# A change to a kernel

A Trainium2 kernel in raw Bass. Each change is traced through the code before it is run; then its result is given, and at the end why.

## The inputs

From the reference program:

~~~python
kernel_name = 'mk_conv_seq_d2_conv_nhwc256_4ca787'
~~~

The reference program's inputs, by name, type and shape:

~~~text
x: float32 [4, 64, 256, 256]
L0_conv_z: float32 [1, 256, 33]
L0_conv_Xw1: float32 [33, 64]
L0_conv_Xb1: float32 [64]
L0_conv_Xw2: float32 [64, 64]
L0_conv_Xb2: float32 [64]
L0_conv_Xw3: float32 [64, 64]
L0_conv_Xb3: float32 [64]
L0_conv_Xwo: float32 [64, 64]
L0_conv_Xfreq: float32 [1, 64]
L0_conv_Yw1: float32 [33, 64]
L0_conv_Yb1: float32 [64]
L0_conv_Yw2: float32 [64, 64]
L0_conv_Yb2: float32 [64]
L0_conv_Yw3: float32 [64, 64]
L0_conv_Yb3: float32 [64]
L0_conv_Ywo: float32 [64, 64]
L0_conv_Yfreq: float32 [1, 64]
L0_conv_bias: float32 [64]
L1_conv_weights: float32 [64, 256, 256]
L1_conv_gamma: float32 [64]
L1_conv_beta: float32 [64]
~~~

## The kernel

This version passes the check below. Parts that the changes do not touch are left out, as marked.

~~~python
import math
from contextlib import ExitStack
import concourse.bass as bass
import numpy as np
from concourse import mybir
F32 = mybir.dt.float32
F32R = mybir.dt.float32r
ALU = mybir.AluOpType
ACT = mybir.ActivationFunctionType
P = 128
BLOCKS = 2
SIDE = P * BLOCKS
# ... lines 13 to 16 left out
COL_ZT, COL_W1 = 0, SIDE
# ... lines 18 to 22 left out
ROUND_MAGIC = 1.5 * 2.0 ** 23
TWO_PI_BELOW = float(np.nextafter(np.float32(2.0 * math.pi), np.float32(0.0)))
WARM_FIRST, WARM_LAYER, WARM_TOEPLITZ = 4, 2, 24
# ... lines 26 to 35 stand in the diff
    def __init__(self, body, place):
        self.body, self.place = body, place
    def static(self):
        return isinstance(self.body, int)
    def number(self, offset=0):
        return self.body * UNROLL + (self.place + offset)
    def channel(self, offset=0):
        return self.body * (UNROLL // 2) + (self.place // 2 + offset)
    def trail(self, lag):
        return Step(self.body, self.place - lag)
    def first_of_channel(self):
        return self.place % 2 == 0
    def half(self):
        return self.place % 2
    def slot(self, n):
        return self.place % n
    def ring(self, n):
        return self.place // 2 % n
    def turns_gone(self, n):
        return self.body * (UNROLL // (2 * n)) + self.place // 2 // n
    def turn(self, n):
        return self.body * (UNROLL // (2 * n)) + (self.place // 2 // n + 1)
def run_steps(engine, pairs, fill, last_lag, stage):
    for s in range(fill):
        stage(Step(s // UNROLL, s % UNROLL))
    with engine.Fori(fill // UNROLL, pairs // UNROLL) as body:
        for place in range(UNROLL):
            stage(Step(body, place))
    for s in range(pairs, pairs + last_lag + 1):
        stage(Step(s // UNROLL, s % UNROLL))
def build(nc, x, xt, wt, params, out):
    CH, IMGS = xt.shape[0], xt.shape[2]
    PAIR = IMGS // 2
    PAIRS = CH * 2
    assert IMGS == 4 and PAIRS % UNROLL == 0
    GROUPS = IMGS * BLOCKS
    XR = 4
    NPARAM = params.shape[1]
    def active(st):
        return not st.static() or 0 <= st.number() < PAIRS
    def starts(st):
        return st.first_of_channel() and active(st)
    def ending(st, count):
        return st.static() and PAIRS - count <= st.number() < PAIRS
    def last_pair(st):
# ... lines 81 to 92 stand in the diff
    def wait_chan(eng, sem, st, offset):
        if not st.static() or st.channel(offset) > 0:
            eng.wait_ge(sem, st.channel(offset))
    with ExitStack() as ctx:
        def sb(name, shape, dt=F32):
            return ctx.enter_context(nc.sbuf_tensor(name, shape, dt))
        def ps(name, shape):
            return ctx.enter_context(nc.psum_tensor(name, shape, F32))
        def sem(name):
            return ctx.enter_context(nc.semaphore(name))
        pad_dram = nc.dram_tensor("filters_padded", [2, CH, PAD], F32, kind="Internal")
        own_dram = nc.dram_tensor("partition_moments", [XR, 2 * P], F32, kind="Internal")
        par = sb("par", [P, NPARAM])
# ... lines 106 to 110 left out
        xt_sb = sb("xt_sb", [P, XR, IMGS, BLOCKS, SIDE])
        x_sb = sb("x_sb", [P, 4, BLOCKS, PAIR, SIDE])
        xh = sb("xh", [P, 4, PAIR, SIDE], F32R)
        xl = sb("xl", [P, 4, PAIR, SIDE], F32R)
        toep_whole = sb("toep_whole", [P, XR, 2, SIDE])
        toep = sb("toep", [P, 2, 2, 2, SIDE], F32R)
        uh = sb("uh", [P, 2, BLOCKS, PAIR, SIDE], F32R)
        ul = sb("ul", [P, 2, BLOCKS, PAIR, SIDE], F32R)
        z_sb = sb("z_sb", [P, XR, 2, BLOCKS, PAIR, SIDE])
        out_sb = sb("out_sb", [P, 4, BLOCKS, PAIR, SIDE])
        zh = sb("zh", [P, 2, BLOCKS, PAIR, SIDE], F32R)
        zl = sb("zl", [P, 2, BLOCKS, PAIR, SIDE], F32R)
        w_sb = sb("w_sb", [P, 2, BLOCKS, SIDE])
        wh = sb("wh", [P, 2, BLOCKS, SIDE], F32R)
        wl = sb("wl", [P, 2, BLOCKS, SIDE], F32R)
# ... lines 126 to 128 left out
        own = sb("own", [P, XR, 2])
        everyone = sb("everyone", [P, 2, 2 * P + 2])
# ... lines 131 to 139 left out
        gain = sb("gain", [P, XR, 1])
        offset = sb("offset", [P, XR, 1])
        shift = sb("shift", [P, XR, GROUPS])
        early = [z_sb[:, i].rearrange("p c k b w -> p (c k b w)") for i in range(XR)]
# ... lines 144 to 153 stand in the diff
        const_ready = sem("const_ready")
        layer_done = sem("layer_done")
        reduced = sem("reduced")
# ... lines 157 to 161 left out
        xt_landed = [sem(f"xt_landed{i}") for i in range(XR)]
        x_landed = [sem(f"x_landed{i}") for i in range(4)]
# ... lines 164 to 171 stand in the diff
        xl_ready = sem("xl_ready")
        wh_ready = sem("wh_ready")
        wl_ready = sem("wl_ready")
        u_done = sem("u_done")
        uh_ready = sem("uh_ready")
        ul_ready = sem("ul_ready")
        y_done = sem("y_done")
        z_ready = sem("z_ready")
        zh_ready = sem("zh_ready")
        zl_ready = sem("zl_ready")
        c_done = sem("c_done")
        c_half_done = sem("c_half_done")
        bn_ready = sem("bn_ready")
        red_ready = sem("red_ready")
        shifted = sem("shifted")
        mean_in = sem("mean_in")
        averaged = sem("averaged")
        neg_mean_ready = sem("neg_mean_ready")
        gathered = sem("gathered")
        spread = [sem(f"spread{i}") for i in range(2)]
# ... lines 192 to 200 left out
        shift_ready = sem("shift_ready")
        norm_done = sem("norm_done")
# ... lines 203 to 205 left out
        stored = [sem(f"stored{i}") for i in range(4)]
# ... lines 207 to 216 left out
        def chan_value(kind, st):
            return par[:, bass.ds(st.channel(COL_CHAN + kind * CH), 1)]
        def z_parts(zs):
            if last_pair(zs):
# ... lines 221 to 227 stand in the diff
            for start, end, landed in ((0, COL_W2, first_landed), (COL_W2, COL_DECAY, weights_landed),
                                       (COL_DECAY, NPARAM, rest_landed)):
                sp.dma_start(par[:, start:end], params[:, start:end]).then_inc(landed, 16)
            def load_xt(m, slot):
                sp.dma_start(xt_sb[:, slot, :, :, :].rearrange("p b k h -> p (b k h)"),
                             xt[m, :, :, :, :].rearrange("p b k h -> p (b k h)"))\
                    .then_inc(xt_landed[slot], 16)
            def load_x(m, h, slot):
                sp.dma_start(x_sb[:, slot, :, :, :].rearrange("p k b w -> p (k b w)"),
                             x[m, :, h, :, :, :].rearrange("p k b w -> p (k b w)"))\
                    .then_inc(x_landed[slot], 16)
            def load_w(m, slot):
                sp.dma_start(w_sb[:, slot, :, :].rearrange("p k w -> p (k w)"),
                             wt[m, :, :, :].rearrange("p k w -> p (k w)"))\
                    .then_inc(w_landed[slot], 16)
# ... lines 243 to 257 left out
            def stage(st):
                done = st.trail(LAG_STORE)
                if active(done):
                    m, h = done.channel(), done.half()
                    normed = z_sb[:, done.ring(XR), h] if ending(done, 4) else out_sb[:, done.slot(4)]
                    if ending(done, 2):
                        for k in range(BLOCKS - h):
                            sp.wait_ge(last_done, BLOCKS * h + k + 1)
# ... lines 266 to 268 left out
                    else:
                        wait(sp, norm_done, done, 1)
                        sp.dma_start(out[m, :, h, :, :, :].rearrange("p k b w -> p (k b w)"),
                                     normed.rearrange("p k b w -> p (k b w)"))\
# ... lines 273 to 279 stand in the diff
                    wait_chan(sp, wl_ready, ws, -1)
                    load_w(ws.channel(), ws.ring(2))
                xs = st.trail(LAG_LOAD_X)
                if active(xs):
                    wait(sp, z_ready, xs, -3)
                    load_x(xs.channel(), xs.half(), xs.slot(4))
                ts = st.trail(LAG_LOAD_XT)
                if starts(ts) and not (ts.static() and ts.channel() < 2):
                    wait(sp, u_done, ts, -2 * XR + 2)
                    load_xt(ts.channel(), ts.ring(XR))
            run_steps(sp, PAIRS, 2 * UNROLL, LAG_STORE, stage)
            for i in range(4):
                sp.wait_ge(stored[i], 16 * (CH // 2 - i // 2))
            sp.wait_ge(last_stored, 16 * 3)
        @block.gpsimd
        def _(pool):
            nc.gpsimd.memset(filt[:, 0:P], 0.0).then_inc(const_ready, 1)
# ... lines 297 to 300 left out
            def shift_means(ms):
                r = ms.ring(XR)
                wait(pool, red_ready, ms, 2)
                wait(pool, bn_ready, ms, 2)
                means = stat[:, r].rearrange("p g (b s) -> p (g b) s", b=PAIR)[:, :, 1]
                nc.gpsimd.tensor_tensor(means, means, red[:, r], ALU.add).then_inc(shifted, 1)
            def inverse_deviation(vs):
                r = vs.ring(XR)
                wait_chan(pool, veps_ready, vs, 1)
                nc.gpsimd.tensor_tensor(rstd[:, r], veps[:, r], minus_half[:, :], ALU.pow).then_inc(rstd_ready, 1)
            def late_gain_and_offset(vs):
                r, m = vs.ring(XR), vs.channel()
                turn = m - (CH - 3) + 1
                pool.wait_ge(rstd_ready, m + 1)
                nc.gpsimd.tensor_tensor(gain[:, r], rstd[:, r], chan_column(1, m), ALU.mult).then_inc(late_gain, 1)
                pool.wait_ge(late_gain, turn)
                pool.wait_ge(neg_mean_ready, m + 1)
                nc.gpsimd.tensor_tensor(offset[:, r], neg_mean[:, r], gain[:, r], ALU.mult).then_inc(late_scaled, 1)
# ... lines 319 to 375 stand in the diff
            inverse_deviation(Step(0, PAIRS - 2))
        @block.scalar
        def _(act):
            act.wait_ge(const_ready, 4)
            nc.scalar.activation(sine_loaded[:, :], minus_half[:, :], ACT.Sin)
            for layer in range(3):
# ... lines 382 to 388 stand in the diff
                    act.wait_ge(reduced, 5 * layer + 4 + 2 * i)
                    nc.scalar.activation(hid[:, half], part[:, half], ACT.Sin, scale=TWO_PI_BELOW)\
                        .then_inc(hid_ready, 1)
            def round_u(us):
                if active(us):
                    wait(act, u_done, us, 1)
# ... lines 395 to 480 stand in the diff
                rows = z_sb[:, r, 1, k, b]
                g = (BLOCKS + k) * PAIR + b
                return nc.scalar.activation(rows, rows, ACT.Identity, bias=shift[:, r, g:g + 1], scale=gain[:, r])
# ... lines 484 to 486 left out
            nc.scalar.dma_start(out[CH - 1, :, 1, 1, :, :].rearrange("p b w -> p (b w)"),
                                z_sb[:, r, 1, 1].rearrange("p b w -> p (b w)")).then_inc(last_stored_act, 16)
            act.wait_ge(last_stored_act, 16)
        @block.tensor
        def _(pe):
            def mm(o, a, b, start, stop):
                return nc.tensor.matmul(o, a, b, start=start, stop=stop)
            def keep_warm(count):
                for _ in range(count):
                    mm(ps_c[:, 0], ones[:, :], ones[:, :].unsqueeze(1).broadcast_to([P, SIDE * PAIR // P, P]), True, True)
            pe.wait_ge(const_ready, 4)
# ... lines 498 to 517 stand in the diff
                for a in range(BLOCKS):
                    for h in range(a + 1):
                        cols = slice(P * (a - h), P * (a - h + 1))
                        t_h, t_l = toep[:, t, 0, 0, cols], toep[:, t, 0, 1, cols]
                        mm(ps_z[:, a], t_h, uh[:, s, h], h == 0, False)
                        mm(ps_z[:, a], t_h, ul[:, s, h], False, False)
                        last = mm(ps_z[:, a], t_l, uh[:, s, h], False, h == a)
                last.then_inc(y_done, 1)
            def product_c(cs, bank, blocks=range(BLOCKS), between=None):
                wait_chan(pe, wl_ready, cs, 1)
                wait(pe, zl_ready, cs, 1)
                w = cs.ring(2)
                high, low = z_parts(cs)
                for a in blocks:
                    for k in range(BLOCKS):
# ... lines 533 to 535 left out
                        last = mm(bank[:, a], w_l, high[:, k], False, k == BLOCKS - 1)
                        if between is not None and k == 0:
                            between(CH - 2)
                if BLOCKS - 1 in blocks:
# ... lines 540 to 584 stand in the diff
                pe.wait_ge(mean_in, m + 1)
                mm(ps_avg[:, 0, 2 * (m % 2):2 * (m % 2) + 2], ones[:, :].bitcast(F32), own[:, m % XR], True, True).then_inc(averaged, 1)
            def average_last():
                pe.wait_ge(mean_in, CH)
# ... lines 589 to 591 left out
                mm(ps_avg[:, 0, 2:4], ones[:, :].bitcast(F32), own[:, (CH - 1) % XR], True, True).then_inc(averaged, 1)
            def average_moment(m):
                pe.wait_ge(moment_in, m - (CH - 2) + 1)
# ... lines 595 to 607 stand in the diff
        def _(dve):
            dve.wait_ge(first_landed, 16)
            nc.vector.tensor_scalar(freq_turns[:, :], par[:, COL_FREQ:COL_FREQ + 1], 1.0 / (2.0 * math.pi),
                                    None, ALU.mult).then_inc(reduced, 1)
            dve.wait_ge(reduced, 1)
            nc.vector.tensor_scalar(bias_turns[:, :], par[:, COL_BIAS:COL_BIAS + 3], freq_turns[:, 0:1],
# ... lines 614 to 620 stand in the diff
                    if i == 0:
                        dve.wait_ge(reduced, 5 * layer + 2)
                    else:
                        dve.wait_ge(second_arg, layer + 1)
                    nc.vector.tensor_scalar(turns[:, half], arg[:, half], ROUND_MAGIC, ROUND_MAGIC,
                                            ALU.add, ALU.subtract).then_inc(reduced, 1)
# ... lines 627 to 629 left out
                    nc.vector.tensor_tensor(part[:, half], arg[:, half], turns[:, half], ALU.subtract)\
                        .then_inc(reduced, 1)
            dve.wait_ge(rest_landed, 16)
# ... lines 633 to 639 stand in the diff
                e, r = vs.ring(2), vs.ring(XR)
                dve.wait_ge(spread[e], vs.turn(2) * 16)
                everyones = everyone[:, e].rearrange("p (n two) -> p two n", two=2)
# ... lines 643 to 645 left out
                wait_chan(dve, mean_stat_ready, vs, 1)
                nc.vector.memset(spacer[:, :], 0.0)
                nc.vector.bn_aggr(mean_var[:, e], mean_stat[:, e]).then_inc(totals_ready, 1)
                wait_chan(dve, totals_ready, vs, 1)
                wait_chan(dve, var_sum_ready, vs, 1)
# ... lines 651 to 654 left out
            def gain_and_offset(vs):
                r = vs.ring(XR)
                wait_chan(dve, neg_mean_ready, vs, 1)
                wait_chan(dve, rstd_ready, vs, 1)
                nc.vector.tensor_scalar(gain[:, r], rstd[:, r], chan_value(1, vs), None, ALU.mult)\
                    .then_inc(gain_ready, 1)
                wait_chan(dve, gain_ready, vs, 1)
                nc.vector.tensor_scalar(offset[:, r], neg_mean[:, r], gain[:, r], chan_value(2, vs),
                                        ALU.mult, ALU.add).then_inc(offset_ready, 1)
            def mean_of_partition(ms):
                r = ms.ring(XR)
                wait_chan(dve, shifted, ms, 1)
                nc.vector.memset(spacer[:, :], 0.0)
                nc.vector.bn_aggr(own[:, r], stat[:, r].rearrange("p g s -> p (g s)"))\
                    .then_inc(mean_in, 1)
            def whole_z(zs):
                r, h = zs.ring(XR), zs.half()
                dve.wait_ge(x_landed[zs.slot(4)], zs.turn(2) * 16)
                wait(dve, norm_done, zs, 1 - 2 * XR)
                wait(dve, y_done, zs, 1)
                nc.vector.scalar_tensor_tensor(
                    out=z_sb[:, r, h].rearrange("p k b w -> p (k b w)"),
                    in0=x_sb[:, zs.slot(4)].rearrange("p k b w -> p (k b w)"),
                    scalar=chan_value(0, zs), in1=ps_z[:, :, :, :].rearrange("p k b w -> p (k b w)"),
                    op0=ALU.mult, op1=ALU.add).then_inc(z_ready, 1)
            def reduce_block(cs, bank, k, b):
                r, h = cs.ring(XR), cs.half()
                g = (h * BLOCKS + k) * PAIR + b
                return nc.vector.tensor_tensor_reduce(
                    products[:, cs.slot(2), k, b], z_sb[:, r, h, k, b], bank[:, k, b],
                    1.0 / math.sqrt(SIDE), 0.0, ALU.mult, ALU.add, red[:, r, g:g + 1])
            def reduce_rows(cs, bank):
                wait(dve, c_done, cs, 1)
                for k in range(BLOCKS):
                    for b in range(PAIR):
                        last = reduce_block(cs, bank, k, b)
                last.then_inc(red_ready, 1)
            def statistics(zs):
                wait(dve, z_ready, zs, 1)
                r, h = zs.ring(XR), zs.half()
                for k in range(BLOCKS):
# ... lines 696 to 729 stand in the diff
            def deviation_of_means(vs):
                r, e = vs.ring(XR), vs.ring(2)
# ... lines 732 to 743 left out
            def whole_variance(vs, count):
                r, e = vs.ring(XR), vs.ring(2)
                dve.wait_ge(averaged, count)
                dve.wait_ge(var_sum_ready, vs.channel(1))
                nc.vector.tensor_scalar(veps[:, r], ps_avg[:, 1, e:e + 1], var_sum[:, e], None, ALU.add)\
                    .then_inc(veps_ready, 1)
            def norm_rows(vs, h, k, b):
                r, g = vs.ring(XR), (h * BLOCKS + k) * PAIR + b
                rows = z_sb[:, r, h, k, b]
                return nc.vector.tensor_scalar(rows, rows, gain[:, r], shift[:, r, g:g + 1], ALU.mult, ALU.add)
# ... lines 754 to 760 stand in the diff
            for k, b in ((0, 0), (0, 1), (1, 0)):
                reduce_block(end[1], ps_c, k, b)
            deviation_of_means(before)
            mean_and_variance(before)
            reduce_block(end[1], ps_c, 1, 1).then_inc(red_ready, 1)
# ... lines 766 to 775 stand in the diff
            dve.wait_ge(red_ready, PAIRS - 1)
            dve.wait_ge(bn_ready, PAIRS)
            means = stat[:, r].rearrange("p g (b s) -> p (g b) s", b=PAIR)[:, :, 1]
# ... lines 779 to 781 left out
            nc.vector.bn_aggr(own[:, r], stat[:, r].rearrange("p g s -> p (g s)")).then_inc(mean_in, 1)
# ... lines 783 to 824 left out
    for col, name in ((COL_W2, "w2"), (COL_W3, "w3"), (COL_WO, "wo")):
# ... lines 826 to 843 left out
~~~

## The check

Each version is built for the chip and then run in the instruction-level simulator with its race detector on. The run must end, and the outputs must be finite and agree with the reference within bounds. A version can fail by a data race, a semaphore race, a deadlock, NaN or inf, wrong values, a read of memory that it has not written, or a refusal by the build. The simulator fills memory that was never written with NaN and refuses most reads of bytes that still belong to an earlier tile.

## Change 1, to the kernel above

~~~diff
--- before.py
+++ after.py
@@ -26,10 +26,9 @@
 UNROLL = 8
 LOAD_AHEAD = 4
 LAG_T = 1
-LAG_W, LAG_U, LAG_Z, LAG_RED = 2, 2, 3, 4
-LAG_MEAN = 6
-LAG_SPREAD, LAG_TOTAL, LAG_POWER, LAG_NORM = 7, 8, 9, 10
-LAG_LOAD_XT, LAG_LOAD_T, LAG_LOAD_W, LAG_LOAD_X = 1, 3, 3, 5
+LAG_W, LAG_U, LAG_Z, LAG_PARTS, LAG_RED = 3, 2, 3, 4, 5
+LAG_MEAN, LAG_GATHER, LAG_SPREAD, LAG_TOTAL, LAG_NORM = 6, 7, 8, 10, 11
+LAG_LOAD_XT, LAG_LOAD_T, LAG_LOAD_W, LAG_LOAD_X = 1, 2, 5, 5
 LAG_STORE = LOAD_AHEAD + LAG_NORM + 1
 END_STEPS = 1
 class Step:
@@ -81,12 +80,8 @@
         return st.static() and st.number() == PAIRS - 1
     def first_channel(st):
         return st.static() and st.channel() == 0
-    def toeplitz_step(st):
-        if st.static() and 2 <= st.number() <= 3:
-            return st.trail(0 if st.number() == 2 else LAG_T + 1)
-        return st.trail(LAG_T)
-    def second_pair(st):
-        return st.static() and st.number() == 1
+    def late(st):
+        return st.static() and st.number() >= PAIRS
     def wait(eng, sem, st, offset):
         if not st.static() or st.number(offset) > 0:
             eng.wait_ge(sem, st.number(offset))
@@ -144,10 +139,10 @@
         filt = early[2][:, 0:PAD]
         arg, turns, part, hid = (early[3][:, i * SIDE:(i + 1) * SIDE] for i in range(4))
         HALVES = [slice(P * i, P * (i + 1)) for i in range(2)]
-        ps_u = ps("ps_u", [P, BLOCKS, PAIR, SIDE])
+        ps_u = ps("ps_u", [P, 2, BLOCKS, PAIR, SIDE])
         ps_z = ps("ps_z", [P, BLOCKS, PAIR, SIDE])
         ps_c = ps("ps_c", [P, BLOCKS, PAIR, SIDE])
-        ps_avg = ps("ps_avg", [P, 2, SIDE * PAIR])
+        ps_avg = ps_u[:, 1].rearrange("p k b w -> p k (b w)")
         first_landed = sem("first_landed")
         weights_landed = sem("weights_landed")
         rest_landed = sem("rest_landed")
@@ -164,8 +159,8 @@
         t_landed = [sem(f"t_landed{i}") for i in range(XR)]
         w_landed = [sem(f"w_landed{i}") for i in range(2)]
         first_s_landed = sem("first_s_landed")
-        first_sh_ready = sem("first_sh_ready")
-        first_sl_ready = sem("first_sl_ready")
+        th_right_ready = sem("th_right_ready")
+        tl_right_ready = sem("tl_right_ready")
         th_ready = sem("th_ready")
         tl_ready = sem("tl_ready")
         xh_ready = sem("xh_ready")
@@ -221,7 +216,7 @@
                 return uh[:, 0], ul[:, 0]
             return zh[:, zs.slot(2)], zl[:, zs.slot(2)]
         def u_bank(us):
-            return ps_c if second_pair(us) else ps_u
+            return ps_u[:, us.slot(2)]
         block = ctx.enter_context(nc.Block())
         @block.sync
         def _(sp):
@@ -273,7 +268,7 @@
                             .then_inc(stored[done.slot(4)], 16)
                 ts = st.trail(LAG_LOAD_T)
                 if starts(ts) and not first_channel(ts):
-                    wait(sp, u_done, ts, -2 * XR + 2)
+                    wait(sp, y_done, ts, -2 * XR + 1)
                     load_toeplitz(ts.channel(), ts.ring(XR))
                 ws = st.trail(LAG_LOAD_W)
                 if starts(ws) and not (ws.static() and ws.channel() < 1):
@@ -319,57 +314,67 @@
                 pool.wait_ge(late_scaled, turn)
                 nc.gpsimd.tensor_tensor(offset[:, r], offset[:, r], chan_column(2, m), ALU.add)\
                     .then_inc(late_offset, 1)
-            def stage(st):
-                ms = st.trail(LAG_MEAN)
-                if starts(ms) and not ending(ms, 4):
-                    shift_means(ms)
-                def low_toeplitz(ts, parts):
-                    t = ts.ring(2)
-                    wait_chan(pool, th_ready, ts, 1)
-                    nc.gpsimd.tensor_tensor(toep[:, t, parts, 1], toep_whole[:, ts.ring(XR), parts],
-                                            toep[:, t, parts, 0].bitcast(F32), ALU.subtract)\
-                        .then_inc(tl_ready, 1)
-                ts = toeplitz_step(st)
-                if starts(ts):
-                    if first_channel(ts):
-                        pool.wait_ge(first_sh_ready, 1)
-                        nc.gpsimd.tensor_tensor(toep[:, 0, 1, 1], toep_whole[:, 0, 1],
-                                                toep[:, 0, 1, 0].bitcast(F32), ALU.subtract)\
-                            .then_inc(first_sl_ready, 1)
-                    elif ts.static() and ts.channel() == 1:
-                        pass
-                    else:
-                        low_toeplitz(ts, slice(0, 2))
-                if active(st):
-                    wait(pool, xh_ready, st, 1)
-                    r, h = st.ring(XR), st.half()
-                    nc.gpsimd.tensor_tensor(xl[:, st.slot(4)], xt_sb[:, r, PAIR * h:PAIR * (h + 1), 0],
-                                            xh[:, st.slot(4)].bitcast(F32), ALU.subtract)\
-                        .then_inc(xl_ready, 1)
-                if starts(ts) and first_channel(ts):
-                    low_toeplitz(ts, slice(0, 1))
-                elif starts(ts) and ts.static() and ts.channel() == 1:
-                    low_toeplitz(ts, slice(0, 2))
-                ws = st.trail(LAG_W)
-                if starts(ws):
-                    r = ws.ring(2)
-                    wait_chan(pool, wh_ready, ws, 1)
-                    nc.gpsimd.tensor_tensor(wl[:, r], w_sb[:, r], wh[:, r].bitcast(F32),
-                                            ALU.subtract).then_inc(wl_ready, 1)
-                vs = st.trail(LAG_POWER)
-                if starts(vs) and not ending(vs, 6):
-                    inverse_deviation(vs)
+            def low_toeplitz(ts, part, high, low):
+                t = ts.ring(2)
+                wait_chan(pool, high, ts, 1)
+                nc.gpsimd.tensor_tensor(toep[:, t, part, 1], toep_whole[:, ts.ring(XR), part],
+                                        toep[:, t, part, 0].bitcast(F32), ALU.subtract).then_inc(low, 1)
+            def low_x(xs):
+                wait(pool, xh_ready, xs, 1)
+                r, h = xs.ring(XR), xs.half()
+                nc.gpsimd.tensor_tensor(xl[:, xs.slot(4)], xt_sb[:, r, PAIR * h:PAIR * (h + 1), 0],
+                                        xh[:, xs.slot(4)].bitcast(F32), ALU.subtract).then_inc(xl_ready, 1)
+            def low_z(zs):
+                wait(pool, zh_ready, zs, 1)
+                r, h = zs.ring(XR), zs.half()
+                high, low = z_parts(zs)
+                nc.gpsimd.tensor_tensor(low, z_sb[:, r, h], high.bitcast(F32), ALU.subtract)\
+                    .then_inc(zl_ready, 1)
+            def low_w(ws):
+                r = ws.ring(2)
+                wait_chan(pool, wh_ready, ws, 1)
+                nc.gpsimd.tensor_tensor(wl[:, r], w_sb[:, r], wh[:, r].bitcast(F32),
+                                        ALU.subtract).then_inc(wl_ready, 1)
+            def late_stage(st):
+                if st.number() == PAIRS:
+                    low_z(Step(0, PAIRS - 4))
+                    shift_means(Step(0, PAIRS - 6))
+                    inverse_deviation(Step(0, PAIRS - 10))
+                elif st.number() == PAIRS + 1:
+                    inverse_deviation(Step(0, PAIRS - 8))
                 zs = st.trail(LAG_Z)
                 if last_pair(zs):
                     inverse_deviation(Step(0, PAIRS - 6))
                     late_gain_and_offset(Step(0, PAIRS - 6))
                 if active(zs):
-                    wait(pool, zh_ready, zs, 1)
-                    r, h = zs.ring(XR), zs.half()
-                    high, low = z_parts(zs)
-                    nc.gpsimd.tensor_tensor(low, z_sb[:, r, h], high.bitcast(F32), ALU.subtract)\
-                        .then_inc(zl_ready, 1)
-            run_steps(pool, PAIRS, 2 * UNROLL, LAG_MEAN - 3, stage)
+                    low_z(zs)
+                if st.number() == PAIRS:
+                    low_w(Step(0, PAIRS - 2))
+            def stage(st):
+                if late(st):
+                    late_stage(st)
+                    return
+                zs = st.trail(LAG_PARTS)
+                if active(zs):
+                    low_z(zs)
+                if st.first_of_channel():
+                    low_x(st)
+                    if first_channel(st):
+                        low_x(st.trail(-1))
+                    low_toeplitz(st, 1, th_right_ready, tl_right_ready)
+                    if not first_channel(st):
+                        low_x(st.trail(-1))
+                    ms, vs = st.trail(LAG_MEAN), st.trail(LAG_TOTAL)
+                    if active(ms):
+                        shift_means(ms)
+                    if active(vs):
+                        inverse_deviation(vs)
+                else:
+                    low_toeplitz(st.trail(LAG_T), 0, th_ready, tl_ready)
+                    ws = st.trail(LAG_W)
+                    if active(ws):
+                        low_w(ws)
+            run_steps(pool, PAIRS, 2 * UNROLL, 3, stage)
             shift_means(Step(0, PAIRS - 4))
             inverse_deviation(Step(0, PAIRS - 4))
             late_gain_and_offset(Step(0, PAIRS - 4))
@@ -382,7 +387,7 @@
                 act.wait_ge(layer_done, 2 * layer + 2)
                 if layer == 0:
                     act.wait_ge(bias_turns_ready, 1)
-                nc.scalar.activation(arg[:, HALVES[1]], ps_u[:, 1, 0, 0:P], ACT.Identity,
+                nc.scalar.activation(arg[:, HALVES[1]], ps_u[:, 0, 1, 0, 0:P], ACT.Identity,
                                      bias=bias_turns[:, layer:layer + 1], scale=freq_turns[:, 0:1])\
                     .then_inc(second_arg, 1)
                 for i, half in enumerate(HALVES):
@@ -395,86 +400,124 @@
                     wait(act, y_done, us, -1)
                     nc.scalar.activation(uh[:, us.slot(2)], u_bank(us)[:, :, :, :], ACT.Copy)\
                         .then_inc(uh_ready, 1)
-            def stage(st):
-                filling = st.static() and st.number() <= 4
-                if filling:
-                    round_u(st.trail(LAG_U))
-                def high_toeplitz(ts):
-                    r = ts.ring(XR)
-                    parts = slice(0, 2)
-                    if first_channel(ts):
-                        parts = slice(0, 1)
-                        act.wait_ge(first_s_landed, 16)
-                        nc.scalar.activation(toep[:, 0, 1, 0], toep_whole[:, 0, 1], ACT.Copy)\
-                            .then_inc(first_sh_ready, 1)
+            def high_x(xs):
+                r, h = xs.ring(XR), xs.half()
+                if h == 0:
+                    act.wait_ge(xt_landed[r], xs.turn(XR) * 16)
+                wait(act, u_done, xs, -3)
+                nc.scalar.activation(xh[:, xs.slot(4)], xt_sb[:, r, PAIR * h:PAIR * (h + 1), 0],
+                                     ACT.Copy).then_inc(xh_ready, 1)
+            def high_right_toeplitz(ts):
+                r = ts.ring(XR)
+                if first_channel(ts):
+                    act.wait_ge(first_s_landed, 16)
+                else:
                     act.wait_ge(t_landed[r], ts.turn(XR) * 16)
-                    wait(act, y_done, ts, -2)
-                    nc.scalar.activation(toep[:, ts.ring(2), parts, 0], toep_whole[:, r, parts], ACT.Copy)\
-                        .then_inc(th_ready, 1)
-                ts = toeplitz_step(st)
-                if active(st):
-                    r, h = st.ring(XR), st.half()
-                    if h == 0:
-                        act.wait_ge(xt_landed[r], st.turn(XR) * 16)
-                    wait(act, u_done, st, -3)
-                    nc.scalar.activation(xh[:, st.slot(4)], xt_sb[:, r, PAIR * h:PAIR * (h + 1), 0],
-                                         ACT.Copy).then_inc(xh_ready, 1)
-                if starts(ts):
-                    high_toeplitz(ts)
-                ws = st.trail(LAG_W)
-                if starts(ws):
-                    r = ws.ring(2)
-                    act.wait_ge(w_landed[r], ws.turn(2) * 16)
-                    wait(act, c_done, ws, -2)
-                    nc.scalar.activation(wh[:, r], w_sb[:, r], ACT.Copy).then_inc(wh_ready, 1)
-                if not filling:
-                    round_u(st.trail(LAG_U))
-                no = st.trail(LAG_NORM)
-                if starts(no) and not ending(no, 2):
-                    r = no.ring(XR)
+                wait(act, u_done, ts, -2)
+                nc.scalar.activation(toep[:, ts.ring(2), 1, 0], toep_whole[:, r, 1], ACT.Copy)\
+                    .then_inc(th_right_ready, 1)
+            def high_left_toeplitz(ts):
+                r = ts.ring(XR)
+                act.wait_ge(t_landed[r], ts.turn(XR) * 16)
+                wait(act, y_done, ts, -2)
+                nc.scalar.activation(toep[:, ts.ring(2), 0, 0], toep_whole[:, r, 0], ACT.Copy)\
+                    .then_inc(th_ready, 1)
+            def high_w(ws):
+                r = ws.ring(2)
+                act.wait_ge(w_landed[r], ws.turn(2) * 16)
+                wait(act, c_done, ws, -2)
+                nc.scalar.activation(wh[:, r], w_sb[:, r], ACT.Copy).then_inc(wh_ready, 1)
+            def high_z(zs):
+                wait(act, z_ready, zs, 1)
+                if last_pair(zs):
+                    wait(act, y_done, zs, 0)
+                else:
+                    wait(act, c_done, zs, -1)
+                r, h = zs.ring(XR), zs.half()
+                nc.scalar.activation(z_parts(zs)[0], z_sb[:, r, h], ACT.Copy).then_inc(zh_ready, 1)
+            def gather_means(ms):
+                r = ms.ring(XR)
+                wait_chan(act, mean_in, ms, 1)
+                nc.scalar.dma_start(own_dram[r:r + 1, :].rearrange("o (p n) -> (o p) n", n=2), own[:, r])\
+                    .then_inc(gathered, 16)
+            def spread_means(ss):
+                act.wait_ge(gathered, ss.channel(1) * 16)
+                nc.scalar.dma_start(everyone[:, ss.ring(2), 0:2 * P],
+                                    bass.AP(own_dram, ss.ring(XR) * 2 * P, [[0, P], [1, 2 * P]]))\
+                    .then_inc(spread[ss.ring(2)], 16)
+            def norm(no):
+                r, h = no.ring(XR), no.half()
+                if no.first_of_channel():
                     if ending(no, 6):
                         act.wait_ge(late_offset, no.channel() - (CH - 3) + 1)
                     else:
                         wait_chan(act, offset_ready, no, 1)
                     nc.scalar.activation(shift[:, r], red[:, r], ACT.Identity, bias=offset[:, r],
                                          scale=gain[:, r]).then_inc(shift_ready, 1)
+                    wait_chan(act, shift_ready, no, 1)
+                to = out_sb[:, no.slot(4)]
+                if ending(no, 4):
+                    to = z_sb[:, r, h]
+                elif not no.static() or no.channel() > 1:
+                    act.wait_ge(stored[no.slot(4)], no.turns_gone(2) * 16)
+                for k in range(BLOCKS):
+                    for b in range(PAIR):
+                        g = (h * BLOCKS + k) * PAIR + b
+                        last = nc.scalar.activation(to[:, k, b], z_sb[:, r, h, k, b], ACT.Identity,
+                                                    bias=shift[:, r, g:g + 1], scale=gain[:, r])
+                last.then_inc(norm_done, 1)
+            def late_stage(st):
+                if st.number() == PAIRS:
+                    high_z(Step(0, PAIRS - 4))
+                    norm(Step(0, PAIRS - 11))
+                    spread_means(Step(0, PAIRS - 8))
+                round_u(st.trail(LAG_U))
+                no = st.trail(LAG_NORM - 1)
                 if active(no) and not ending(no, 2):
-                    if no.first_of_channel():
-                        wait_chan(act, shift_ready, no, 1)
-                    r, h = no.ring(XR), no.half()
-                    to = out_sb[:, no.slot(4)]
-                    if ending(no, 4):
-                        to = z_sb[:, r, h]
-                    elif not no.static() or no.channel() > 1:
-                        act.wait_ge(stored[no.slot(4)], no.turns_gone(2) * 16)
-                    for k in range(BLOCKS):
-                        for b in range(PAIR):
-                            g = (h * BLOCKS + k) * PAIR + b
-                            last = nc.scalar.activation(to[:, k, b], z_sb[:, r, h, k, b], ACT.Identity,
-                                                        bias=shift[:, r, g:g + 1], scale=gain[:, r])
-                    last.then_inc(norm_done, 1)
-                ms = st.trail(LAG_MEAN)
-                if starts(ms) and not ending(ms, 4):
-                    r = ms.ring(XR)
-                    wait_chan(act, mean_in, ms, 1)
-                    nc.scalar.dma_start(own_dram[r:r + 1, :].rearrange("o (p n) -> (o p) n", n=2), own[:, r])\
-                        .then_inc(gathered, 16)
-                ss = st.trail(LAG_SPREAD)
-                if starts(ss) and not ending(ss, 4):
-                    act.wait_ge(gathered, ss.channel(1) * 16)
-                    nc.scalar.dma_start(everyone[:, ss.ring(2), 0:2 * P],
-                                        bass.AP(own_dram, ss.ring(XR) * 2 * P, [[0, P], [1, 2 * P]]))\
-                        .then_inc(spread[ss.ring(2)], 16)
+                    norm(no)
+                if st.number() == PAIRS:
+                    gather_means(Step(0, PAIRS - 6))
+                elif st.number() == PAIRS + 1:
+                    spread_means(Step(0, PAIRS - 6))
                 zs = st.trail(LAG_Z)
                 if active(zs):
-                    wait(act, z_ready, zs, 1)
-                    if last_pair(zs):
-                        wait(act, y_done, zs, 0)
-                    else:
-                        wait(act, c_done, zs, -1)
-                    r, h = zs.ring(XR), zs.half()
-                    nc.scalar.activation(z_parts(zs)[0], z_sb[:, r, h], ACT.Copy).then_inc(zh_ready, 1)
-            run_steps(act, PAIRS, 2 * UNROLL, LAG_NORM, stage)
+                    high_z(zs)
+                if st.number() == PAIRS:
+                    high_w(Step(0, PAIRS - 2))
+            def stage(st):
+                if late(st):
+                    late_stage(st)
+                    return
+                zs, no = st.trail(LAG_PARTS), st.trail(LAG_NORM)
+                if st.first_of_channel():
+                    if active(zs):
+                        high_z(zs)
+                    round_u(st.trail(LAG_U))
+                    high_x(st)
+                    if first_channel(st):
+                        high_x(st.trail(-1))
+                    high_right_toeplitz(st)
+                    if not first_channel(st):
+                        high_x(st.trail(-1))
+                    if active(no):
+                        norm(no)
+                    ss = st.trail(LAG_SPREAD)
+                    if active(ss):
+                        spread_means(ss)
+                else:
+                    round_u(st.trail(LAG_U))
+                    if active(zs):
+                        high_z(zs)
+                    ms = st.trail(LAG_GATHER)
+                    if active(ms):
+                        gather_means(ms)
+                    if active(no):
+                        norm(no)
+                    high_left_toeplitz(st.trail(LAG_T))
+                    ws = st.trail(LAG_W)
+                    if active(ws):
+                        high_w(ws)
+            run_steps(act, PAIRS, 2 * UNROLL, LAG_NORM - 1, stage)
             act.wait_ge(last_shift, 1)
             r = (CH - 1) % XR
             def norm_last(k, b):
@@ -498,20 +541,20 @@
             keep_warm(WARM_FIRST)
             pe.wait_ge(first_landed, 16)
             for i, half in enumerate(HALVES):
-                mm(ps_u[:, i, 0, 0:P], par[:, COL_W1:COL_W1 + P],
+                mm(ps_u[:, 0, i, 0, 0:P], par[:, COL_W1:COL_W1 + P],
                    par[:, COL_ZT + half.start:COL_ZT + half.stop], True, True).then_inc(layer_done, 1)
             pe.wait_ge(weights_landed, 16)
             for layer, col in enumerate((COL_W2, COL_W3, COL_WO)):
                 keep_warm(WARM_LAYER)
                 for i, half in enumerate(HALVES):
                     pe.wait_ge(hid_ready, 2 * layer + 1 + i)
-                    mm(ps_u[:, i, 0, 0:P], par[:, col:col + P], hid[:, half], True, True)\
+                    mm(ps_u[:, 0, i, 0, 0:P], par[:, col:col + P], hid[:, half], True, True)\
                         .then_inc(layer_done, 1)
             pe.wait_ge(filt_ready, 2)
             keep_warm(WARM_TOEPLITZ)
             def product_y(zs):
-                if first_channel(zs):
-                    pe.wait_ge(tl_ready, 1)
+                if zs.first_of_channel():
+                    wait_chan(pe, tl_ready, zs, 1)
                 wait(pe, ul_ready, zs, 1)
                 wait(pe, z_ready, zs, 0)
                 s, t = zs.slot(2), zs.ring(2)
@@ -540,45 +583,54 @@
                     last.then_inc(c_done, 1)
                 else:
                     last.then_inc(c_half_done, 1)
+            def product_u(us):
+                r, t = us.ring(XR), us.ring(2)
+                first = first_channel(us) and us.first_of_channel()
+                if first:
+                    pe.wait_ge(th_right_ready, 1)
+                elif us.first_of_channel() or first_channel(us):
+                    wait_chan(pe, tl_right_ready, us, 1)
+                wait(pe, xl_ready, us, 1)
+                wait(pe, ul_ready, us, -1)
+                s = us.slot(4)
+                places = [(h, b, slice(P * h, P * (h + 1))) for h in range(BLOCKS) for b in range(PAIR)]
+                for h, b, rows in places:
+                    o = u_bank(us)[:, h, b, :]
+                    mm(o, xh[:, s, b, rows], toep[:, t, 1, 0, :], b == 0 or not first, False)
+                    if not first:
+                        mm(o, xh[:, s, b, rows], toep[:, t, 1, 1, :], False, False)
+                    mm(o, xl[:, s, b, rows], toep[:, t, 1, 0, :], False, False)
+                    last = mm(o[:, P:SIDE], xt_sb[:, r, PAIR * us.half() + b, 1, rows],
+                              toep_whole[:, r, 1, 0:P], False, not first)
+                if first:
+                    pe.wait_ge(tl_right_ready, 1)
+                    for h, b, rows in places:
+                        last = mm(u_bank(us)[:, h, b, :], xh[:, s, b, rows], toep[:, t, 1, 1, :], False,
+                                  b == PAIR - 1)
+                last.then_inc(u_done, 1)
+            def late_stage(st):
+                if st.number() == PAIRS:
+                    wait(pe, red_ready, Step(0, PAIRS - 5), 0)
+                    product_c(Step(0, PAIRS - 5), ps_c)
+                product_u(st.trail(LAG_U))
+                product_y(st.trail(LAG_Z))
+                wait(pe, red_ready, Step(0, PAIRS - 4), 0)
+                product_c(Step(0, PAIRS - 4), ps_c, [st.number() - PAIRS])
             def stage(st):
-                us = st.trail(LAG_U)
-                if active(us):
-                    r, t = us.ring(XR), us.ring(2)
-                    first = first_channel(us) and not second_pair(us)
-                    if first:
-                        pe.wait_ge(first_sh_ready, 1)
-                    elif us.first_of_channel():
-                        wait_chan(pe, tl_ready, us, 1)
-                    wait(pe, xl_ready, us, 1)
-                    if not second_pair(us):
-                        wait(pe, ul_ready, us, 0)
-                    s = us.slot(4)
-                    places = [(h, b, slice(P * h, P * (h + 1))) for h in range(BLOCKS) for b in range(PAIR)]
-                    for h, b, rows in places:
-                        o = u_bank(us)[:, h, b, :]
-                        mm(o, xh[:, s, b, rows], toep[:, t, 1, 0, :], b == 0 or not first, False)
-                        if not first:
-                            mm(o, xh[:, s, b, rows], toep[:, t, 1, 1, :], False, False)
-                        mm(o, xl[:, s, b, rows], toep[:, t, 1, 0, :], False, False)
-                        last = mm(o[:, P:SIDE], xt_sb[:, r, PAIR * us.half() + b, 1, rows],
-                                  toep_whole[:, r, 1, 0:P], False, not first)
-                    if first:
-                        pe.wait_ge(first_sl_ready, 1)
-                        for h, b, rows in places:
-                            last = mm(u_bank(us)[:, h, b, :], xh[:, s, b, rows], toep[:, t, 1, 1, :], False,
-                                      b == PAIR - 1)
-                    last.then_inc(u_done, 1)
+                if late(st):
+                    late_stage(st)
+                    return
+                if st.first_of_channel():
+                    for us in (st.trail(LAG_U), st.trail(LAG_U - 1)):
+                        if active(us):
+                            product_u(us)
+                cs = st.trail(LAG_RED)
+                if active(cs):
+                    wait(pe, red_ready, cs, 0)
+                    product_c(cs, ps_c)
                 zs = st.trail(LAG_Z)
                 if active(zs):
                     product_y(zs)
-                cs = st.trail(LAG_RED)
-                if st.static() and st.number() >= PAIRS:
-                    late = Step(0, PAIRS - 4)
-                    wait(pe, red_ready, late, 0)
-                    product_c(late, ps_c, [st.number() - PAIRS])
-                elif active(cs):
-                    wait(pe, red_ready, cs, 0)
-                    product_c(cs, ps_c)
             run_steps(pe, PAIRS, UNROLL, END_STEPS, stage)
             end = [Step(0, i) for i in range(PAIRS - 3, PAIRS)]
             def average_first(m):
@@ -595,13 +647,13 @@
                 mm(ps_avg[:, 1, m % 2:m % 2 + 1], ones[:, :].bitcast(F32), last_moment[:, m % 2], True, True)\
                     .then_inc(averaged, 1)
             product_y(end[2])
-            product_c(end[0], ps_u)
+            product_c(end[0], ps_u[:, 0])
             pe.wait_ge(red_ready, PAIRS - 3)
             product_c(end[1], ps_c)
             pe.wait_ge(red_ready, PAIRS - 2)
-            product_c(end[2], ps_u, [0], average_first)
+            product_c(end[2], ps_u[:, 0], [0], average_first)
             average_moment(CH - 2)
-            product_c(end[2], ps_u, [1])
+            product_c(end[2], ps_u[:, 0], [1])
             average_last()
             average_moment(CH - 1)
         @block.vector
@@ -614,7 +666,7 @@
                                     None, ALU.mult).then_inc(bias_turns_ready, 1)
             for layer in range(3):
                 dve.wait_ge(layer_done, 2 * layer + 1)
-                nc.vector.tensor_scalar(arg[:, HALVES[0]], ps_u[:, 0, 0, 0:P],
+                nc.vector.tensor_scalar(arg[:, HALVES[0]], ps_u[:, 0, 0, 0, 0:P],
                                         par[:, COL_BIAS + layer:COL_BIAS + layer + 1],
                                         freq_turns[:, 0:1], ALU.add, ALU.mult).then_inc(reduced, 1)
                 for i, half in enumerate(HALVES):
@@ -633,7 +685,7 @@
             dve.wait_ge(const_ready, 4)
             for i in range(2):
                 dve.wait_ge(layer_done, 7 + i)
-                nc.vector.tensor_tensor(filt[:, P + P * i:P + P * (i + 1)], ps_u[:, i, 0, 0:P],
+                nc.vector.tensor_tensor(filt[:, P + P * i:P + P * (i + 1)], ps_u[:, 0, i, 0, 0:P],
                                         par[:, COL_DECAY + P * i:COL_DECAY + P * (i + 1)], ALU.mult)\
                     .then_inc(filt_ready, 1)
             def totals(vs):
@@ -696,34 +748,49 @@
                     last = nc.vector.bn_stats(stat[:, r, h * BLOCKS + k],
                                               z_sb[:, r, h, k].rearrange("p b w -> p w b"))
                 last.then_inc(bn_ready, 1)
+            def low_u(us):
+                wait(dve, uh_ready, us, 1)
+                nc.vector.tensor_tensor(ul[:, us.slot(2)], u_bank(us)[:, :, :, :],
+                                        uh[:, us.slot(2)].bitcast(F32), ALU.subtract).then_inc(ul_ready, 1)
+            def late_stage(st):
+                if st.number() == PAIRS:
+                    reduce_rows(Step(0, PAIRS - 5), ps_c)
+                    totals(Step(0, PAIRS - 10))
+                    gain_and_offset(Step(0, PAIRS - 10))
+                low_u(st.trail(LAG_U))
+                if st.number() == PAIRS:
+                    mean_of_partition(Step(0, PAIRS - 6))
+                    whole_z(st.trail(LAG_Z))
+                    statistics(Step(0, PAIRS - 4))
+                    statistics(Step(0, PAIRS - 3))
+                else:
+                    totals(Step(0, PAIRS - 8))
+                    whole_z(st.trail(LAG_Z))
+                    gain_and_offset(Step(0, PAIRS - 8))
+                    reduce_rows(Step(0, PAIRS - 4), ps_c)
             def stage(st):
-                gs = st.trail(LAG_NORM)
-                if starts(gs):
-                    gain_and_offset(gs)
+                if late(st):
+                    late_stage(st)
+                    return
+                us, cs, zs, bs = (st.trail(lag) for lag in (LAG_U, LAG_RED, LAG_Z, LAG_PARTS))
+                if active(us):
+                    low_u(us)
+                if st.first_of_channel() and active(bs):
+                    statistics(bs)
+                if active(cs):
+                    reduce_rows(cs, ps_c)
+                vs = st.trail(LAG_TOTAL)
+                if starts(vs):
+                    totals(vs)
+                if active(zs):
+                    whole_z(zs)
+                if starts(vs):
+                    gain_and_offset(vs)
                 ms = st.trail(LAG_MEAN)
                 if starts(ms):
                     mean_of_partition(ms)
-                us = st.trail(LAG_U)
-                if active(us):
-                    wait(dve, uh_ready, us, 1)
-                    nc.vector.tensor_tensor(ul[:, us.slot(2)], u_bank(us)[:, :, :, :],
-                                            uh[:, us.slot(2)].bitcast(F32), ALU.subtract)\
-                        .then_inc(ul_ready, 1)
-                zs = st.trail(LAG_Z)
-                if active(zs):
-                    whole_z(zs)
-                cs = st.trail(LAG_RED)
-                if st.static() and st.number() >= PAIRS:
-                    if st.number() == PAIRS + 1:
-                        gain_and_offset(Step(0, PAIRS - 8))
-                        reduce_rows(Step(0, PAIRS - 4), ps_c)
-                elif active(cs):
-                    reduce_rows(cs, ps_c)
-                if active(zs) and not ending(zs, 2):
-                    statistics(zs)
-                vs = st.trail(LAG_TOTAL)
-                if starts(vs):
-                    totals(vs)
+                if not st.first_of_channel() and active(bs):
+                    statistics(bs)
             run_steps(dve, PAIRS, 2 * UNROLL, END_STEPS, stage)
             end = [Step(0, i) for i in range(PAIRS - 3, PAIRS)]
             before, final = Step(0, PAIRS - 4), Step(0, PAIRS - 2)
@@ -754,7 +821,7 @@
             totals(Step(0, PAIRS - 6))
             whole_z(end[2])
             statistics(end[1])
-            reduce_rows(end[0], ps_u)
+            reduce_rows(end[0], ps_u[:, 0])
             statistics(end[2])
             mean_of_partition(before)
             wait(dve, c_done, end[1], 1)
@@ -766,10 +833,10 @@
             whole_variance(before, 2)
             dve.wait_ge(c_half_done, 2)
             for b in range(PAIR):
-                reduce_block(end[2], ps_u, 0, b)
+                reduce_block(end[2], ps_u[:, 0], 0, b)
             wait(dve, c_done, end[2], 1)
             for b in range(PAIR):
-                last = reduce_block(end[2], ps_u, 1, b)
+                last = reduce_block(end[2], ps_u[:, 0], 1, b)
             last.then_inc(last_red, 1)
             r = final.ring(XR)
             dve.wait_ge(last_red, 1)
~~~

### Trace

1. Hunks, in order.
- Lags: W 3, Z 3, PARTS 4, RED 5, MEAN 6, GATHER 7, SPREAD 8, TOTAL 10, NORM 11; load lags T 2, W 5.
- `late` replaces `toeplitz_step` and `second_pair`.
- `ps_u` gets two slots; `ps_avg` becomes a view of `ps_u[:, 1]`.
- `first_sh_ready`/`first_sl_ready` become `th_right_ready`/`tl_right_ready`; `u_bank` selects by slot.
- SP: the Toeplitz load waits on `y_done`.
- Pool, ACT, PE and DVE stages are rewritten, each with a `late_stage`.
- Filter MLP, PE tail and DVE tail index `ps_u[:, 0]`.

2. PSUM space. `ps_u` is 2·2·2·256·4 = 8192 B, four banks; `ps_z` and `ps_c` are 4096 B each, two banks apiece. The total is 16384 B, exactly eight banks. Slot 0 is banks 0-1 of `ps_u`, slot 1 the next two. The view "p k b w -> p k (b w)" gives [P, 2, 512], the old `ps_avg` shape. `ps_u[:, 0, i, 0, 0:P]` has the right rank, and `filt_ready` 2 gates reuse of slot 0.

3. Can the averages overwrite live u data in slot 1? Its last user is pair PAIRS-1. The averages follow `product_y(end[2])`, which waits `ul_ready` ≥ PAIRS; `low_u` itself waited for `uh_ready`, so both readers are finished. `product_c(end[0], ps_u[:, 0])` reuses slot 0 after u(PAIRS-2), and `ul_ready` covers that as well.

4. Steady u banks. At even s PE runs u(s-2), u(s-1), c(s-5), y(s-3); at odd s c(s-5), y(s-3). u(n) waits `ul_ready` ≥ n-1, hence pairs through n-2, the previous user of its slot. At s=8 u(6) waits 5 and u(7) waits 6, supplied by DVE steps 6 and 7. ACT and DVE never share a u bank at once, because `low_u` waits `uh_ready`.

5. First trips. ACT s=0: high x0, x1, right Toeplitz 0. Pool s=0: low x0, x1, low right. PE s=2: u(0) waits `th_right_ready` 1, finishes after `tl_right_ready` 1; u(1) takes the ordinary branch and waits `tl_right_ready` 1. In u(0), b=1 has start False; the b=0 start cleared the bank's bits, so the first write overwrites, as the Trainium skill on PSUM states. y(0) at s=3 waits `tl_ready` 1, from Pool s=1.

6. Toeplitz reuse. Right high part of pair n waits `u_done` ≥ n-2, pairs through n-3: channel c-2 is pairs n-4 and n-3. The left part waits `y_done` ≥ n-2, likewise. Low parts follow the high ones by semaphore.

7. SP now waits `y_done` ≥ n-7 instead of `u_done` ≥ n-6. Does pair n-7's direct read of `toep_whole[:, r, 1, 0:P]` escape? For n=16 the count is 9, so y(8) is done. PE issues u(8) and u(9) at step 10, y(8) at step 11. The Trainium skill's TensorE page says matmuls complete in program order, so u(9) is done. y(8) also waited `tl_ready` of channel 4, which covers ACT and Pool readers of the left half; u waited for the right one. The second turn of `t_landed[r]` cannot reach an unfinished first-turn wait either.

8. Other operand rings. `high_x(s+1)` waits `u_done` ≥ s-2, pairs through s-3, slot of s-3 free. `high_w(W)` waits `c_done` ≥ W-2, both pairs of channel c-2. `load_w` waits `wl_ready` ≥ c-1. `high_z` waits `c_done` through z-2. `whole_z(z)` waits `norm_done` ≥ z-7, through z-8; that also protects `red`, `gain` and `shift` of ring 4.

9. Is `everyone[e]` overwritten early? Spread(V) follows gather(V), which waits mean_in(V). DVE step V+6 runs totals(V-4) before `mean_of_partition(V)`, so the reader precedes the increment; Vector's queue is FIFO. Gather(M) at ACT step M+7 and spread(M) at M+8 leave one gather in flight at a time. At the end, spread(PAIRS-8) waits before gather(PAIRS-6), and spread(PAIRS-6) comes after totals(PAIRS-10). Ordered.

10. Same-step cycle at even s. DVE: low_u(s-2), statistics(s-4), reduce(s-5), totals(s-10), whole_z(s-3), gain, mean(s-6). Pool: low_z(s-4), x, right Toeplitz, x, shift_means(s-6), inverse(s-10). Shift needs red and bn through s-5, reached by the reduce just before totals. Inverse needs totals; gain needs inverse; mean needs shift. ACT reaches norm(s-11) after high_z(s-4), u and x work that needs only DVE step s-1 or PE's first products, so whole_z(s-3) gets its `norm_done`. At odd s, norm(s-11) needs offset from DVE step s-1. No loop.

11. SP against the others. Store(s-16) needs ACT step s-5. ACT step T needs xt from SP T+1 and Toeplitz from SP T+2, gated by stores of ACT T-4 and T-3. Norm(N) at ACT N+11 needs store(N-4), SP step N+12, gated by ACT N+7. x for whole_z at n+3 comes at SP n+5, gated by ACT n. W arrives at SP W+5, gated by ACT W, before ACT W+3. Progress holds.

12. Hand-over at PAIRS. In-loop last items: u(PAIRS-3), y(PAIRS-4), c(PAIRS-6), statistics(PAIRS-5), norm(PAIRS-12), mean(PAIRS-8), gather(PAIRS-8), low_w(PAIRS-4). Late PAIRS supplies c(-5), u(-2), y(-3), c(-4) block 0, statistics(-4, -3), norms -11 and -10, mean(-6), low_w(-2). Nothing is skipped or repeated. DVE gives offset(-10) before waiting for uh(-2), while ACT issues `round_u` before norm(-10). Pool's inverse(-10) follows work whose inputs exist.

13. PAIRS+1 and +2. DVE totals(-8), whole_z(-2) needs norm -10, gain(-8), reduce(-4). ACT gives u(-1), norm(-9), spread(-6), z(-2). Then norm(-8), z(-1); Pool inverse(-6) waits DVE tail totals(-6), whose spread is issued. ACT runs to PAIRS+10, norm lag 10, through pair PAIRS-3. `uh[:, 0]` reuse waits `y_done` PAIRS-1.

14. Fori arithmetic: fill 16 with lag 11 starts at pair 5; slot 1, `turns_gone(2)` = 4 + (-3) = 1, 16 counts, store of pair 1. Correct. SP's first loop load waits `y_done` 14-7 = 7, positive.

15. Left-out lines (243-257, totals internals) are not altered. No fault was found. The riskiest access is SP's overwrite of `toep_whole`, closed by `wait(sp, y_done, ts, -2 * XR + 1)` with PE program order and the per-channel `tl_ready` wait. The forecast is a pass.

Verdict before the run: it passes the check (chance of passing: 83 in 100).

### Result

The version passed the check. It also gave the right result on a Trainium2 chip.

## Why change 1 passed

A near version deadlocked:

~~~text
DeadlockException: Deadlock detected!
simulate(): machine quiescent with 30 timeline(s) still parked — deadlock:
  core 0 I-1254: parked on SemWait { wait: SyncWait { sync_type: semaphore, id: 175, ant_name: Some("late_offset"), wait_mode: sem_ge_imm, wait_value: Some(2), wait_reg: None }, receive_overhead_ns: 8 }
  core 0 I-2059: parked on SemWait { wait: SyncWait { sync_type: semaphore, id: 133, ant_name: Some("wl_ready"), wait_mode: sem_ge_imm, wait_value: Some(64), wait_reg: None }, receive_overhead_ns: 12 }
[cut]
~~~

From that version to this one:

~~~diff
--- before.py
+++ after.py
@@ -349,4 +349,6 @@
                 if active(zs):
                     low_z(zs)
+                if st.number() == PAIRS:
+                    low_w(Step(0, PAIRS - 2))
             def stage(st):
                 if late(st):
@@ -481,4 +483,6 @@
                 if active(zs):
                     high_z(zs)
+                if st.number() == PAIRS:
+                    high_w(Step(0, PAIRS - 2))
             def stage(st):
                 if late(st):
~~~

The easiest break is the last weight split. `LAG_W` becomes 3, and `low_w` and `high_w` run only on odd steps, for `st.trail(LAG_W)`. The last ordinary step, PAIRS-1, therefore handles pair PAIRS-4, channel CH-2. Channel CH-1 falls to step PAIRS+1, but `late(st)` diverts that step to `late_stage`. There only `high_w(Step(0, PAIRS - 2))` on ACT and `low_w(Step(0, PAIRS - 2))` on Pool prepare it.

The near version lacks both calls. `wl_ready` then receives 63 increments. The message shows a wait for 64, which fits `wait_chan(pe, wl_ready, cs, 1)` with CH = 64. It is likely first met in `product_c(end[1], ps_c)`, since `end[0]` needs only 63. PE then never reaches the averages that `whole_variance(before, 2)` needs. The second parked wait, `late_offset` for 2, is likely ACT's norm of PAIRS-4, whose increment comes from Pool after that variance.

The rule comes from the code: each channel's `wl_ready` increment must be issued once, and where a stage returns into `late_stage`, that late stage or the code after `run_steps` must supply what the lag leaves over. In the passing version the pair of calls brings the count to 64. The simulator and the chip run both passed.

The trace in hindsight. The forecast was right. Step 12 decided it: it recounted the hand-over, with the loop ending at low_w(PAIRS-4) and the late stage adding low_w(-2). It did not name the matching `high_w` call or the counts 63 and 64, which the near version's message makes visible. Step 15 set aside left-out lines, among them the internals of `totals`, as unaltered. The pass settles, for the inputs run, the progress arguments of steps 10, 11 and 13, and the checker found no race in the buffer reuse of steps 3, 7 and 9.

To carry over. When a lag grows and the final steps are diverted to a separate late stage, list for each engine the last item the ordinary stage issues, then check that the late stage and the code after `run_steps` together issue every remaining item up to the largest count that any wait demands.
